# A change to a kernel

A Trainium2 kernel in raw Bass. Each change is traced through the code before it is run; then its result is given, and at the end why.

## The inputs

The reference program's inputs, by name, type and shape:

~~~text
x: float32 [8, 512, 256]
ctx_1024: float32 [8, 512, 256]
L0_attn_w_qkv: float32 [256, 768]
L0_attn_w_proj: float32 [256, 256]
L0_xattn_Wq: float32 [256, 256]
L0_xattn_bq: float32 [256]
L0_xattn_Wk: float32 [256, 256]
L0_xattn_bk: float32 [256]
L0_xattn_Wv: float32 [256, 256]
L0_xattn_bv: float32 [256]
L0_xattn_Wo: float32 [256, 256]
L0_xattn_bo: float32 [256]
L0_ffn_wqkv: float32 [2, 256, 1536]
L0_ffn_q_scale: float32 [2, 64]
L0_ffn_k_scale: float32 [2, 64]
L0_ffn_wo: float32 [2, 512, 256]
L0_ffn_ln_g: float32 [2, 256]
L0_ffn_ln_b: float32 [2, 256]
L0_ffn_w1: float32 [2, 256, 1364]
L0_ffn_b1: float32 [2, 1364]
L0_ffn_w2: float32 [2, 682, 256]
L0_ffn_b2: float32 [2, 256]
~~~

## The kernel

This version passes the check below. Parts that the changes do not touch are left out, as marked.

~~~python
from contextlib import ExitStack
import numpy as np
import concourse.bass as bass
from concourse import mybir
F32 = mybir.dt.float32
F32R = mybir.dt.float32r
BF16 = mybir.dt.bfloat16
ALU = mybir.AluOpType
ACT = mybir.ActivationFunctionType
AX = mybir.AxisListType.X
P = 128
S = 512
# ... lines 13 to 39 left out
CROSS_ORDER = (
# ... lines 41 to 51 left out
    (70, "heads_hi", (1, 0), -1), (71, "out_hi", (0,), 2), (72, "ot", (3,), 1), (73, "val_out", (0,), -1), (74, "val", (1,), -1),
# ... lines 53 to 55 left out
FIRST_BATCH = (
    ("tr", 0), ("tr_hi", 0), ("tr", 1), ("tr_hi", 1), ("tr_lo", 0), ("tr_lo", 1), ("rope", 0, 0), ("rope_out", 0, 0), ("mix", 0, 0),
    ("rope", 0, 1), ("rope_out", 0, 1), ("mix", 0, 1), ("rope", 1, 0), ("rope_out", 1, 0), ("mix_sum", 0, 0), ("heads_hi", 0, 0), ("mix_sum", 0, 1),
    ("rope", 1, 1), ("rope_out", 1, 1), ("heads_hi", 0, 1), ("heads_lo", 0, 0), ("heads_lo", 0, 1),
# ... lines 60 to 62 left out
LAST_STEP = (
# ... lines 64 to 68 left out
    (35, "proj", (NV - 3, 0)), (35, "res", (NV - 3, 0)), (35, "stats", (NV - 3, 0)), (35, "rstd", (NV - 3, 0)), (35, "norm", (NV - 3, 0)),
    (37, "proj", (NV - 3, 1)), (37, "res", (NV - 3, 1)), (37, "stats", (NV - 3, 1)), (37, "rstd", (NV - 3, 1)), (37, "norm", (NV - 3, 1)),
    (39, "scale", (NV - 2, 0)), (39, "scale", (NV - 2, 1)), (45, "out_hi", (NV - 2, 0)), (45, "out_lo", (NV - 2, 0)),
    (46, "out_hi", (NV - 2, 1)), (46, "out_lo", (NV - 2, 1)), (46, "add_bo", (NV - 1,)),
    (50, "proj", (NV - 2, 0)), (46, "res", (NV - 2, 0)), (46, "stats", (NV - 2, 0)), (46, "rstd", (NV - 2, 0)), (46, "norm", (NV - 2, 0)),
    (52, "proj", (NV - 2, 1)), (48, "res", (NV - 2, 1)), (48, "stats", (NV - 2, 1)), (48, "rstd", (NV - 2, 1)), (48, "norm", (NV - 2, 1)),
# ... lines 75 to 78 left out
LAST_BATCH = (
    (-3.146, "inv", ()), (-1.407, "inv_out", ()), (2.196, "spread", ()), (-0.509, "scale", (0,)), (-0.692, "out_hi", (0,)), (-0.177, "scale", (1,)),
    (0.068, "out_lo", (0,)), (-0.011, "out_hi", (1,)), (0.444, "out_lo", (1,)), (0.354, "res", (0,)), (0.923, "stats", (0,)), (1.38, "res", (1,)),
    (1.507, "stats", (1,)), (0.264, "proj", (0,)), (1.375, "rstd", (0,)), (1.431, "proj", (1,)), (2.256, "rstd", (1,)), (1.633, "norm_last", (0,)),
# ... lines 83 to 91 left out
def head_stages():
    out = []
    orders = [(range(0, NB), SELF_ORDER), (range(NB, NV), CROSS_ORDER)]
    lags = [k for _, order in orders for _, _, _, k in order]
# ... lines 96 to 98 left out
    last = {(kind,) + part for _, kind, part in LAST_STEP} | {(kind, NV - 1) + part for _, kind, part in LAST_BATCH} | set(LAST_HEADS)
    places = {}
    def put(step, place, stage):
        places.setdefault(96 * step + place, []).append(stage)
    for step in range(min(lags), NV + max(lags)):
        for batches, order in orders:
            for place, kind, part, k in order:
# ... lines 106 to 109 left out
                if vb == NB - 1 and (kind, part) == ("rope", (1, 1)):
# ... lines 111 to 113 left out
                if vb == NB - 1 and (kind, part) == ("val", (1,)):
# ... lines 115 to 121 left out
        if step == 3:
            put(step, 62, ("fold",))
    for slot, kind, part in LAST_STEP:
        put(NV - 1, 3 * slot + 2, (kind,) + part)
    for n in range(16 * min(lags), 16 * NV + LAG + 1):
        for half in range(2):
            slot = 2 * n + half
            for i in range(2):
                a, b = n, n - LAG
                both = [("score", b // 16, b // 4 % 4, b % 4, half, i), ("amax", a // 16, 4 * (a // 4 % 4) + 2 * i + 1 - half, a % 4)]
                out += [s for s in (both if half == 0 else both[::-1]) if 0 <= s[1] < NV]
                out += places.pop(3 * slot + i, ())
            if half and 0 <= n - LAG - 1 < 16 * NV:
                p = n - LAG - 1
                out.append(("pv", p // 16, p // 4 % 4, p % 4))
# ... lines 137 to 140 left out
WINDOW_ORDER = (
    ("wmax", 0, 0), ("wmax", 1, 0), ("wexp", 3, 1), ("wtr", 0, 0), ("wqn", 1, -1), ("wqkt", 0, -1), ("wtrh", 1, 0), ("wtr", 1, 0), ("wqkt", 1, -1),
    ("wqkl", 1, -1), ("wqkl", 0, -1), ("wqkh", 1, -1), ("wscale", 1, 1), ("wadd", 0, -2), ("wqkh", 0, -1), ("wtrh", 0, 0), ("wrecip", 1, 1),
    ("wpv", 0, 2), ("wv", None, 0), ("wscale", 2, 1), ("wpv", 1, 2), ("chore_lo", None, 1), ("wtrl", 0, 0), ("wtrl", 1, 0), ("woh", None, 2),
    ("wscore", 1, 0), ("wqk", 0, -3), ("wscale", 3, 1), ("wsum", 1, -2), ("wpt", 0, 1), ("wexp", 0, 0), ("wexp", 1, 0), ("wptc", (0, 1), 1),
    ("wqk", 1, -3), ("wvo", 0, -1), ("wol", None, 2), ("wpt", 1, 1), ("wmax", 2, 0), ("wptc", (0, 0), 1), ("wadd", 1, -2), ("chore", None, -3),
    ("wsq", 0, -3), ("wmax", 3, 0), ("wrecip", 0, 0), ("wvo", 1, -1), ("wsum", 0, -3), ("wrot", 0, -3), ("wscale", 0, 0), ("wrot", 1, -3),
    ("wsq", 1, -3), ("wptc", (1, 0), 1), ("wscore", 0, -1), ("wres", None, 2), ("wptc", (1, 1), 1), ("wexp", 2, 0), ("wrn", None, -2),
)
def window_turn(kind, part, L, u):
    if kind == "wvo":
# ... lines 152 to 154 left out
        if part == 0 and 0 <= u < NU:
            return [("wval", L, u)]
# ... lines 157 to 164 left out
def window_stages(L, chores):
# ... lines 166 to 171 left out
    first = min(k for _, _, k in WINDOW_ORDER)
    last = max(k + (BEHIND if kind == "wvo" else 0) for kind, _, k in WINDOW_ORDER)
    for n in range(first + L, NU + last):
        for place, (kind, part, k) in enumerate(WINDOW_ORDER):
            u = n - k
            while seam and seam[0][0] <= n + (place + 0.5) / len(WINDOW_ORDER):
                out.append(seam.pop(0)[1])
            if kind in ("wtr", "wtrh", "wtrl"):
                if n >= 0 and n % 4 == 0 and n // 4 + 1 < NB:
                    out.append((kind, L, n // 4 + 1, part))
            elif kind == "chore":
                if chores:
                    held.append(chores.pop(0))
                    out += held[-1][0]
            elif kind == "chore_lo":
# ... lines 187 to 190 left out
    out += [stage for _, stage in seam]
# ... lines 192 to 196 left out
def window_first(L):
    return [("wzero", L)] + [(kind, L, 0, half) for kind in ("wtr", "wtrh", "wtrl") for half in range(2)]
def window_fill(L):
    first = min(k for _, _, k in WINDOW_ORDER)
    return [s for kind, part, k in WINDOW_ORDER if k == first and kind not in ("wtr", "wtrh", "wtrl") for s in window_turn(kind, part, L, 0)]
# ... lines 202 to 209 left out
def mlp_stages(L, chores):
    out = [("mout", L, 2), ("mshift", L, 2)]
    for n in range(NB + 2):
        if n == NB:
            out += [("mpart", L, NB - 1, i) for i in range(4)]
        for slot, kind, part, k in MLP_ORDER:
            b = n - k
            if b < 0 or b >= NB:
                continue
            if L == 0 and kind in ("fstat", "frstd", "fnorm", "fstore", "yload", "mres"):
                continue
            if not (kind == "mup" and b == 0 and part[0] < 5 or kind in ("mnorm", "mtr") and b == 1):
                out.append((kind, L, b) + part)
            if L == 0 and kind == "mtail" and b == NB - 1:
                out += window_first(1) + window_fill(1)
# ... lines 225 to 230 stand in the diff
    out += [("load_rot", 1), ("rot", 1)]
    out += mlp_stages(0, [[("load_qkv", 1, 2 * k), ("load_qkv", 1, 2 * k + 1)] for k in range(5)] + [[("split_qkv", 1, k)] for k in range(10)])
    out += [("load_mlp", 1)]
    out += window_stages(1, 3 * [([], [])] + [([("split_mlp", 1, k)], [("split_mlp_lo", 1, k)]) for k in range(14)])
    out += mlp_stages(1, [])
    return out
CROSSED = ("rope", "bias1", "val", "proj", "tr",)
WHOLE = {"rope": 4, "tr": 2}
BANKS = (
    "01245670124567012456701567204156720417204516720451672045617204526417051407514027514620754126075406715240657412067541026754176451"
    "76405176240516742051602156021756024175620147562107456120745612704561270465217046714067145067125460175246014267051420617542601745"
    "26017621076214076251407261540724570245760245176025471602574610275461027564102756412057641267142671042675012476051247152640715246"
# ... lines 243 to 258 left out
def bank_turns(stages):
    turns, n, fills = {}, [0] * 8, [0] * 8
    banks = iter(BANKS)
    def use(key, bank, counted=1):
        n[bank] += 1
        fills[bank] += counted
        turns[key] = (bank, n[bank], fills[bank])
    for s in stages:
        kind, a = s[0], s[1:]
        if s in (("proj", NV - 1, 0), ("proj", NV - 1, 1)):
            use(s, 3)
        elif kind in CROSSED and not (kind in WHOLE and a[0] == 0):
            for k in range(2 if a[-1] == 0 else 0):
                use(s[:-1] + (k,), int(next(banks)))
        elif kind == "maxtr" and len(a) == 3:
            if a[2] == 0:
# ... lines 275 to 280 stand in the diff
        elif kind == "wqk":
            for part in range(2 if a[2] == 0 else 0):
                use(("wqk",) + a[:2] + (part,), part)
        elif kind == "wqkt":
            for part in range(2 if a[2] == 0 else 0):
                use(("wqkt",) + a[:2] + (part,), part)
        elif kind == "wvo":
            if a[2] == 0:
                use(("wval",) + a[:2], 2)
                use(("wout", a[0], a[1] - BEHIND), 3)
        elif kind == "wval":
            use(s, 2)
        elif kind == "wscore":
            for h in range(2):
                use(s + (h,), 4 + h)
        elif kind == "wpt":
            for r in range(2):
                use(s + (r,), 6 + r)
        elif kind == "wpv" and a[2] == 1:
            use(("wo", a[0], a[1]), 3, 0)
        elif kind == "wout":
            use(s, 3)
        elif kind == "mtr":
            use(s, (6 if a[1] else 4) + a[2])
        elif kind == "mup":
            if a[2] < 5:
                use(("gate",) + a, (1, 3 if a[1] else 5)[a[2] % 2])
            use(s, 2 * (a[2] % 2))
        elif kind == "mpart":
            use(("mdown",) + a, 4 + a[2])
        elif kind == "mdown" and a[1] < NB - 1:
            use(s, 4 + a[2] % 2)
    return turns
def last_maxima(vb, half):
    last = {TURNS["amax", vb, h, q][0]: (h, q) for g in range(2 * half, 2 * half + 2) for q in range(4) for h in (4 * g + 1, 4 * g + 3, 4 * g, 4 * g + 2)}
    return last.values()
def places(stages):
    n = {}
    out = {}
# ... lines 320 to 326 stand in the diff
    [f"filled{k}" for k in range(8)] + [f"drained{k}" for k in range(8)] +
    ["ident", "minus_half", "ones_v", "ones", "clear_first", "clear_second", "u_tail", "tab", "bq", "bvo"] +
    [f"x_in{b}" for b in range(NB)] + [f"w_in{k}" for k in range(8)] + [f"x2_out{b}" for b in range(NB)] +
    ["w_hi", "w_lo", "x_hi", "ctx_in", "ctx_lo", "turned", "rope_sum", "heads_hi", "heads_lo", "max_parts", "negmax_in", "pv",
     "ot", "ot_out0", "ot_out1", "oc_in", "sums_in", "recip_rows", "recip_out", "recip_in", "oc_scaled", "oc_hi", "oc_lo", "stats", "mean_var", "var_eps", "rstd", "normed", "normed_last", "x_bo"] +
    [f"rows{s}{t}" for s in range(2) for t in range(2)] +
    [f"crossed_{k}" for k in ("rope", "bias1", "val", "proj", "tr", "wtr", "wqk", "wqkt", "wvo")] +
    ["mask_in", "qks_in", "rot_in", "rot", "cols_in", "u_ones", "xt_zero", "xt_hi"] +
    [f"qkv_in{k}" for k in range(5)] + [f"mlp_in{k}" for k in range(7)] + ["qkv_hi", "qkv_lo", "mlp_hi", "mlp_lo"] +
    ["sq", "q_sumsq", "k_sumsq", "sumsq_max", "rnorm", "q_roped", "k_roped", "k_normed", "qkt_hi", "masked", "expd", "wpv", "recip", "p_scaled", "p_scaled_act", "o_hi"] +
    ["xd_zero", "xs_in0", "xs_in1", "mstats", "mmean", "mvar", "mrstd", "hn", "ht_hi", "ht_lo", "gate5", "u_hi", "u_lo", "y_in", "x_res",
     "fstats", "fmean", "fvar", "frstd", "fnormed", "out"]
)
def build(nc, t):
    with ExitStack() as ctx:
        sem = {n: ctx.enter_context(nc.semaphore("s_" + n)) for n in SEMS}
        PS = ctx.enter_context(nc.psum_tensor("PS", [P, 8, 512], F32))
        X = ctx.enter_context(nc.sbuf_tensor("X", [P, NB, 4, D], F32))
        ident = ctx.enter_context(nc.sbuf_tensor("ident", [P, P], F32))
        mhalf = ctx.enter_context(nc.sbuf_tensor("mhalf", [P, 16], F32))
        def aliases(*tensors):
            with ExitStack() as c:
                return [c.enter_context(nc.sbuf_tensor(*a)) for a in tensors]
# ... lines 350 to 422 left out
        def filled(*stage):
            bank, _, n = TURNS[stage]
            return sem[f"filled{bank}"], n
        def drained(*stage):
            bank, n, _ = TURNS[stage]
            return sem[f"drained{bank}"], n
        def vacant(e, *stage):
            bank, n, _ = TURNS[stage]
# ... lines 431 to 433 left out
        def fills(*stage):
            return sem[f"filled{TURNS[stage][0]}"]
        def drains(*stage):
            return sem[f"drained{TURNS[stage][0]}"]
# ... lines 438 to 482 left out
        def tensor(pe):
            def tr(vb, half):
                if vb < NB:
                    if vb == 0:
                        pe.wait_ge(sem["ident"], 16)
# ... lines 488 to 490 left out
                if vb == 0:
                    bank = vacant(pe, "tr", vb, half)
                    for i in range(4):
                        m = pe.transpose(PS[:, bank, i * P:(i + 1) * P], X[:, vb, i, half * P:(half + 1) * P], ident[:])
                    m.then_inc(fills("tr", vb, half), 1)
# ... lines 496 to 501 left out
                for i in range(4):
                    for r, rows in enumerate(HALVES):
                        k = half ^ r
                        m = pe.transpose(PS[:, TURNS["tr", vb, k][0], i * P + 64 * r:i * P + 64 * r + 64], X[rows, vb % NB, i, k * P:(k + 1) * P], ident[rows, rows])
                        if i == 3:
                            m.then_inc(fills("tr", vb, k) if half else sem["crossed_tr"], 1)
# ... lines 508 to 514 left out
            def project_rows(kind, vb, qk, step):
                if step:
                    crossed(kind, vb, qk, 1)
                for kc in range(2):
                    for n, (a, b) in enumerate(((0, 0), (0, 1), (1, 0))):
                        for r, rows in enumerate(HALVES):
# ... lines 521 to 523 left out
                            if last:
                                m.then_inc(fills(kind, vb, qk, tile) if step else sem["crossed_" + kind], 1)
            def weights_ready(kind, j):
                pe.wait_ge(sem["w_lo"], n_weight(kind, j, 1))
            def rope(vb, qk, tile):
                pe.wait_ge(*drained("tr", vb, 0))
                pe.wait_ge(*drained("tr", vb, 1))
                weights_ready(0, qk)
                if vb == 0:
                    bank = vacant(pe, "rope", vb, qk, tile)
                    project(vb, qk, tile, qk, bank).then_inc(fills("rope", vb, qk, tile), 1)
# ... lines 535 to 538 left out
                project_rows("rope", vb, qk, tile)
            def bias1(vb, qk, tile):
                if qk:
                    pe.wait_ge(sem["ctx_lo"], 2 * (vb - NB) + 2)
                else:
                    pe.wait_ge(*drained("tr", vb, 0))
                    pe.wait_ge(*drained("tr", vb, 1))
# ... lines 546 to 549 left out
                project_rows("bias1", vb, qk, tile)
            def val(vb, step):
# ... lines 552 to 557 left out
                for i in range(2):
                    for kc in range(2):
                        for n, (a, b) in enumerate(((0, 0), (0, 1), (1, 0))):
                            for r, rows in enumerate(HALVES):
# ... lines 562 to 565 left out
                                if last:
                                    m.then_inc(fills("val", vb, half) if step else sem["crossed_val"], 1)
            def fold():
# ... lines 569 to 574 left out
                m.then_inc(fills("fold"), 1)
            def amax(vb, h, qt):
# ... lines 577 to 579 left out
                pe.matmul(PS[:, bank, :], QS[rows, s, h // 2, qt * P:(qt + 1) * P], KS[rows, s, h // 2, :],
                          start=True, stop=True).then_inc(fills("amax", vb, h, qt), 1)
            def maxtr(vb, half):
# ... lines 583 to 586 left out
                m.then_inc(fills("maxtr", vb, half), 1)
            def score(vb, g, kt, half, i):
# ... lines 589 to 592 left out
                pe.matmul(PS[:, bank, :], KS[rows, s, pair, kt * P:(kt + 1) * P], QS[rows, s, pair, :],
                          start=True, stop=True).then_inc(fills("score", vb, g, kt, half, i), 1)
            def pv(vb, g, kt):
                if g == 0 and kt == 0:
# ... lines 597 to 599 left out
                    pe.wait_ge(*drained("val", vb, 0))
                    pe.wait_ge(*drained("val", vb, 1))
                for half in range(2):
                    for i in range(2):
                        pe.wait_ge(*drained("score", vb, g, kt, half, i))
# ... lines 605 to 609 left out
                m.then_inc(sem["pv"], 1)
            def project_out_rows(vb, step):
# ... lines 612 to 617 left out
                for i in range(2):
                    for kc in range(2):
                        for n, (a, b) in enumerate(((0, 0), (0, 1), (1, 0))):
                            for r, rows in enumerate(HALVES):
# ... lines 622 to 625 left out
                                if last:
                                    m.then_inc(fills("proj", vb, half) if step else sem["crossed_proj"], 1)
            def proj(vb, half):
# ... lines 629 to 634 left out
                bank = vacant(pe, "proj", vb, half)
# ... lines 636 to 640 left out
                m.then_inc(fills("proj", vb, half), 1)
            def wtr(L, b, half):
                if L:
                    pe.wait_ge(*drained("mdown", 0, b, 3))
                elif b < NB - 1:
# ... lines 646 to 648 left out
                if half == 0:
                    for k in range(2):
                        vacant(pe, "wtr", L, b, k)
                else:
                    crossed("wtr", L, b, 1)
                for i in range(4):
                    for r, rows in enumerate(HALVES):
                        k = half ^ r
                        m = pe.transpose(PS[:, TURNS["wtr", L, b, k][0], i * P + 64 * r:i * P + 64 * r + 64], X[rows, b, i, k * P:(k + 1) * P], ident[rows, rows])
                        if i == 3:
                            m.then_inc(fills("wtr", L, b, k) if half else sem["crossed_wtr"], 1)
            def turned(L, b):
                pe.wait_ge(*drained("wtr", L, b, 0))
                pe.wait_ge(*drained("wtr", L, b, 1))
            def wqk(L, u, step):
                b, i = divmod(u, 4)
                if step:
                    crossed("wqk", L, u, 1)
                else:
# ... lines 668 to 672 left out
                    for part in range(2):
                        vacant(pe, "wqk", L, u, part)
                for kc in range(2):
                    for n, (x, w) in enumerate(((0, 0), (0, 1), (1, 0))):
                        for r, rows in enumerate(HALVES):
# ... lines 678 to 680 left out
                            if last:
                                m.then_inc(fills("wqk", L, u, part) if step else sem["crossed_wqk"], 1)
            def wval(L, u):
# ... lines 684 to 686 left out
                vacant(pe, "wval", L, u)
# ... lines 688 to 690 left out
                m.then_inc(fills("wval", L, u), 1)
            def wvo(L, u, step):
                b, i = divmod(u, 4)
                o = u - BEHIND
                if step:
                    crossed("wvo", L, u, 1)
                else:
                    if o == 0:
                        pe.wait_ge(sem["qkv_lo"], 10 * L + 10)
                    vacant(pe, "wval", L, u)
# ... lines 701 to 705 left out
                for k in range(12):
                    for r, rows in enumerate(HALVES):
                        if step == r:
# ... lines 709 to 711 left out
                            done = fills("wval", L, u)
                        else:
                            c, x, w = outputs[k]
                            m = pe.matmul(PS[:, 3, 0:D], OTr[rows, x, c], WOF[rows, c, w], start=step == k == 0, stop=step == 1 and k == 11)
                            done = fills("wout", L, o)
                        if k == 11:
                            m.then_inc(done if step else sem["crossed_wvo"], 1)
            def wqkt(L, u, step):
                if step:
                    crossed("wqkt", L, u, 1)
                else:
                    pe.wait_ge(sem["q_roped"], tile(L, u))
                    pe.wait_ge(sem["k_normed"], tile(L, u))
                    for part in range(2):
                        vacant(pe, "wqkt", L, u, part)
                for c in range(4):
                    for r, rows in enumerate(HALVES):
                        part = step ^ r
                        m = pe.transpose(PS[:, part, c * P + 64 * r:c * P + 64 * r + 64], RA[rows, u % 2, part, c * P:(c + 1) * P], ident[rows, rows])
                        if c == 3:
                            m.then_inc(fills("wqkt", L, u, part) if step else sem["crossed_wqkt"], 1)
            def wscore(L, u, g):
                i = u % 4
                k0 = 0 if i else P
                if g == 0:
                    pe.wait_ge(*drained("wqkt", L, u, 0))
                    pe.wait_ge(*drained("wqkt", L, u, 1))
                for h in range(2):
                    vacant(pe, "wscore", L, u, g, h)
                keys = slice((i - 1) * P if i else 0, (i + 1) * P)
                for m in range(2):
                    hp = 2 * g + m
                    for n, (q, k) in enumerate(((0, 0), (0, 1), (1, 0))):
                        for h, rows in enumerate(HALVES):
                            last = pe.matmul(PS[:, 4 + h, 256 * m + k0:256 * m + 256], QN[rows, u % 2, q, hp], kT[rows, hp, k, keys], start=n == 0, stop=n == 2)
                            if m == 1 and n == 2:
                                last.then_inc(fills("wscore", L, u, g, h), 1)
            def wpt(L, u, g):
# ... lines 750 to 752 left out
                for r in range(2):
                    vacant(pe, "wpt", L, u, g, r)
                for hh in range(4):
                    for j in js:
                        for r, rows in enumerate(HALVES):
                            at = 64 * (2 * hh + j)
                            m = pe.transpose(PS[:, 6 + r, at:at + 64], PB[rows, u % 2, 4 * g + hh, j * P:(j + 1) * P], ident[rows, rows])
                            if hh == 3 and j == 1:
                                m.then_inc(fills("wpt", L, u, g, r), 1)
            def wpv(L, u, g):
                i = u % 4
                js = (0, 1) if i else (1,)
                pe.wait_ge(*drained("wval", L, u))
                if g == 0:
                    vacant(pe, "wo", L, u)
                for r in range(2):
                    pe.wait_ge(*drained("wpt", L, u, g, r))
# ... lines 770 to 775 left out
                m.then_inc(sem["wpv"], 1)
            def wout(L, u):
# ... lines 778 to 783 left out
                m.then_inc(fills("wout", L, u), 1)
            def mtr(L, b, half):
                pe.wait_ge(sem["hn"], 2 * (NB * L + b) + half + 1)
                bank = vacant(pe, "mtr", L, b, half)
                for i in range(4):
                    m = pe.transpose(PS[:, bank, i * P:(i + 1) * P], HN[:, b % 2, i, half * P:(half + 1) * P], ident[:])
                m.then_inc(fills("mtr", L, b, half), 1)
            def up_group(L, b, w, bank):
                for kc in range(2):
                    m = terms(PS[:, bank, :], [W1[:, kc, k, w * P:(w + 1) * P] for k in range(2)],
                              [HT[:, b % 2, kc, k] for k in range(2)], pe, kc == 0, kc == 1)
                return m
            def mup(L, b, c):
                if c == 0:
                    if b == 0:
                        pe.wait_ge(sem["mlp_lo"], 14 * L + 14)
                    pe.wait_ge(sem["ht_lo"], 2 * (NB * L + b) + 2)
                if c < 5:
                    bank = vacant(pe, "gate", L, b, c)
# ... lines 803 to 808 stand in the diff
                bank = vacant(pe, "mdown", L, b, i)
                for c in range(5):
                    terms(PS[:, bank, 0:D], [UR[b % 2][:, c, k, i * P:(i + 1) * P] for k in range(2)],
                          [W2[:, c, k] for k in range(2)], pe, c == 0, False)
            def mdown(L, b, i):
                if b < NB - 1:
                    mpart(L, b, i)
                if i == 0:
                    pe.wait_ge(sem["u_tail"], NB * L + b + 1)
# ... lines 818 to 824 stand in the diff
                    does[s[0]](*s[1:])
        def scalar(act):
            def split_w(kind, j):
                for kc in range(2):
                    raw, hi, _ = weight_source(kind, j, kc)
                    act.wait_ge(sem[f"w_in{2 * j + kc}"], 16 * (kind + 1))
                    act.copy(hi, raw).then_inc(sem["w_hi"], 1)
            def tr_hi(vb, half):
                act.wait_ge(*filled("tr", vb, half))
                if vb and half == 0:
                    act.wait_ge(*filled("val", vb - 1, 0))
                    act.wait_ge(*filled("val", vb - 1, 1))
                act.copy(xT[:, half, 0], PS[:, TURNS["tr", vb, half][0], :]).then_inc(sem["x_hi"], 1)
            def ctx_hi(vb, kc):
                act.wait_ge(sem["ctx_in"], 16 * (vb - NB + 1))
                for tile in range(2):
                    act.wait_ge(*filled("bias1", vb, 0, tile))
                act.copy(xT[:, kc, 0], tab[:, kc]).then_inc(sem["x_hi"], 1)
            def rope_out(vb, qk, tile):
                act.wait_ge(*filled("rope", vb, qk, tile))
                if vb:
                    act.wait_ge(sem["heads_lo"], n_split(vb - 1, qk, tile))
                act.activation(TM[:, qk, 2 * tile], PS[:, TURNS["rope", vb, qk, tile][0], :], ACT.Copy, scale=1.0 if qk else 0.25).then_inc(
                    drains("rope", vb, qk, tile), 1)
            def bias1_out(vb, qk, tile):
                if vb == NB:
                    act.wait_ge(sem["bq"], 16)
                act.wait_ge(*filled("bias1", vb, qk, tile))
                act.wait_ge(sem["heads_lo"], n_split(vb - 1, qk, tile))
                act.activation(TM[:, qk, tile], PS[:, TURNS["bias1", vb, qk, tile][0], :], ACT.Identity,
                               bias=bq[:, 2 * qk + tile:2 * qk + tile + 1]).then_inc(drains("bias1", vb, qk, tile), 1)
            def heads_hi(vb, qk, tile):
# ... lines 857 to 859 left out
                else:
                    act.wait_ge(*drained("bias1", vb, qk, tile))
# ... lines 862 to 864 left out
            def val_out(vb, half):
                if vb == 0:
                    act.wait_ge(sem["ones_v"], 1)
                if vb >= 2 and half == 0:
                    act.wait_ge(sem["pv"], 16 * (vb - 1))
                act.wait_ge(*filled("val", vb, half))
                src = PS[:, TURNS["val", vb, half][0], :].rearrange("p (t h d) -> p t h d", t=2, d=16)
                for i in range(2):
                    m = act.copy(VP[:, vb % 2, 2 * half + i, :, 0:16], src[:, i])
                m.then_inc(drains("val", vb, half), 1)
            def negmax(vb, half):
                act.wait_ge(*filled("maxtr", vb, half))
                if vb or half:
                    act.wait_ge(sem["negmax_in"], 16 * (2 * vb + half))
                act.activation(NM[0:16], PS[0:16, TURNS["maxtr", vb, half][0], :], ACT.Copy, scale=-1.0).then_inc(drains("maxtr", vb, half), 1)
            def score(vb, g, kt, half, i):
                act.wait_ge(*filled("score", vb, g, kt, half, i))
                n = 16 * vb + 4 * g + kt
                if n >= 2 and half == 0 and i == 0:
                    act.wait_ge(sem["pv"], n - 1)
                act.activation(PT[:, kt % 2, 2 * i + half], PS[:, TURNS["score", vb, g, kt, half, i][0], :], ACT.Exp).then_inc(
                    drains("score", vb, g, kt, half, i), 1)
            def ot(vb, g):
                act.wait_ge(sem["pv"], 16 * vb + 4 * g + 4)
# ... lines 889 to 894 left out
            def split_qkv(L, k):
                if L:
                    hi, _, raw, _ = qkv_source(k)
                    act.wait_ge(sem[f"qkv_in{k // 2}"], 32 * (L + 1))
                    act.copy(hi, raw).then_inc(sem["qkv_hi"], 1)
            def split_mlp(L, k):
                hi, _, raw, _ = mlp_source(k)
                act.wait_ge(sem[f"mlp_in{k // 2}"], 32 * (L + 1))
                act.copy(hi, raw).then_inc(sem["mlp_hi"], 1)
            def wtrh(L, b, half):
                act.wait_ge(*filled("wtr", L, b, half))
                if b >= 2:
                    act.wait_ge(*filled("wval", L, 4 * (b - 2) + 3))
                elif L:
                    act.wait_ge(*filled("mtr", 0, NB - 1, 1))
                act.copy(XT[:, b % 2, half, 0, half:half + S], PS[:, TURNS["wtr", L, b, half][0], :]).then_inc(sem["xt_hi"], 1)
            def wsq(L, u, part):
                act.wait_ge(*filled("wqk", L, u, part))
                if part:
                    act.wait_ge(sem["q_sumsq"], tile(L, u))
                elif tile(L, u) > 1:
                    act.wait_ge(sem["k_sumsq"], tile(L, u) - 1)
                act.activation(SQ[:], PS[:, part, :], ACT.Square).then_inc(sem["sq"], 1)
            def wv(L, u):
                act.wait_ge(*filled("wval", L, u))
                if u >= 3:
                    act.wait_ge(sem["wpv"], nth("wpv", L, u - 3, 1))
                act.copy(V[:, u % 4], PS[:, 2, :]).then_inc(drains("wval", L, u), 1)
            def wqkh(L, u, part):
                act.wait_ge(*filled("wqkt", L, u, part))
                src = PS[:, part, :].rearrange("p (c t) -> p c t", t=P)
                if u >= 2 + part:
                    for h in range(2):
                        act.wait_ge(*filled("wscore", L, u - 2 - part, 1, h))
                act.copy(natural(u, part)[0], src).then_inc(sem["qkt_hi"], 1)
            def wexp(L, u, hp):
                k0 = 0 if u % 4 else P
                if hp % 2:
                    act.wait_ge(*drained("wscore", L, u, hp // 2, 1))
# ... lines 934 to 941 left out
            def wptc(L, u, g, r):
                src = PS[:, 6 + r, :].rearrange("p (m b q) -> p m b q", m=2, b=4)
                dst = PTB[:, 2 * g:2 * g + 2, :, 64 * r:64 * r + 64]
                act.wait_ge(*filled("wpt", L, u, g, r))
                if u:
                    act.wait_ge(sem["wpv"], nth("wpv", L, u - 1, g))
                if u % 4:
                    act.copy(dst, src).then_inc(drains("wpt", L, u, g, r), 1)
                else:
                    for m in range(2):
                        c = act.copy(dst[:, m, 1:4:2], src[:, m, 1:4:2])
                    c.then_inc(drains("wpt", L, u, g, r), 1)
# ... lines 954 to 961 left out
            def woh(L, u):
                act.wait_ge(sem["wpv"], nth("wpv", L, u, 1))
# ... lines 964 to 966 left out
            def mtr(L, b, half):
                bank, n = TURNS["mtr", L, b, half][0], 2 * (NB * L + b) + half
# ... lines 969 to 979 left out
            def mup(L, b, c):
                q, n = c % 2, P if c < 5 else 62
                if c < 5:
                    act.wait_ge(*filled("gate", L, b, c))
                    gate, bias, done = PS[:, TURNS["gate", L, b, c][0], :], cols[:, L, 5 + c:6 + c], drains("gate", L, b, c)
# ... lines 985 to 989 left out
                elif b:
# ... lines 991 to 1003 left out
            does = dict(wscale=wscale, split_w=split_w, tr_hi=tr_hi, ctx_hi=ctx_hi, rope_out=rope_out, bias1_out=bias1_out, heads_hi=heads_hi, val_out=val_out,
# ... lines 1005 to 1009 left out
        def vector(dve):
# ... lines 1011 to 1021 left out
            def tr_lo(vb, half):
                bank = TURNS["tr", vb, half][0]
                dve.wait_ge(sem["x_hi"], n_xhi(vb, half))
                dve.tensor_tensor(xT[:, half, 1], PS[:, bank, :], f(xT[:, half, 0]), ALU.subtract).then_inc(drains("tr", vb, half), 1)
            def mix(vb, qk, tile):
                if vb == 0:
# ... lines 1028 to 1030 left out
                    dve.wait_ge(*drained("rope", vb, qk, tile))
# ... lines 1032 to 1047 left out
            def amax(vb, h, qt):
                dve.wait_ge(*filled("amax", vb, h, qt))
                c = 4 * (h % 2) + h % 8 // 2
                dve.tensor_reduce(MX[:, vb % 2, h // 8, qt, c:c + 1], PS[:, TURNS["amax", vb, h, qt][0], :], AX, ALU.max).then_inc(
                    drains("amax", vb, h, qt), 1)
            def fold():
                dve.wait_ge(*filled("fold"))
                dve.tensor_tensor(bb[:, 1], PS[:, TURNS["fold",][0], 0:D], bb[:, 1], ALU.add).then_inc(drains("fold"), 1)
# ... lines 1056 to 1060 left out
            def res(vb, half):
                b = vb % NB
                xx = X[:, b, 2 * half:2 * half + 2]
                dve.wait_ge(*filled("proj", vb, half))
                if vb >= NB:
                    dve.wait_ge(sem["x_bo"], vb - NB + 1)
                dve.tensor_tensor(xx, PS[:, TURNS["proj", vb, half][0], :].rearrange("p (t d) -> p t d", t=2), xx, ALU.add).then_inc(
                    drains("proj", vb, half), 1)
            def stats(vb, half):
                n, T = 2 * vb + half, LNT[:, half]
                dve.wait_ge(*drained("proj", vb, half))
# ... lines 1072 to 1092 left out
            def split_qkv(L, k):
                if L == 0:
                    hi, lo, raw, _ = qkv_source(k)
# ... lines 1096 to 1099 left out
            def wzero(L):
                if L:
                    dve.wait_ge(*filled("mtr", 0, NB - 1, 1))
                else:
                    dve.wait_ge(sem["pv"], 16 * NV)
                dve.memset(f(XT[:, :, 1, :, 0:1]), 0.0).then_inc(sem["xt_zero"], 1)
            def wtrl(L, b, half):
                dve.wait_ge(sem["xt_hi"], nth("wtrh", L, b, half))
                hi, lo = (XT[:, b % 2, half, k, half:half + S] for k in range(2))
                dve.tensor_tensor(lo, PS[:, TURNS["wtr", L, b, half][0], :], f(hi), ALU.subtract).then_inc(drains("wtr", L, b, half), 1)
            def wrot(L, u, part):
# ... lines 1111 to 1116 left out
                if u >= 2:
                    dve.wait_ge(*filled("wqkt", L, u - 2, part))
# ... lines 1119 to 1125 left out
                m.then_inc(drains("wqk", L, u, part), 1)
# ... lines 1127 to 1129 left out
            def wadd(L, u, part):
                if part:
                    dve.wait_ge(*drained("wqk", L, u, 1))
                    dve.tensor_tensor(RA[:, u % 2, 1], RA[:, u % 2, 1], RB[:, 1], ALU.add).then_inc(sem["k_roped"], 1)
            def wqkl(L, u, part):
# ... lines 1135 to 1138 left out
                m.then_inc(drains("wqkt", L, u, part), 1)
            def wmax(L, u, hp):
                k0 = 0 if u % 4 else P
                g, m = divmod(hp, 2)
                if m == 0:
                    for h in range(2):
                        dve.wait_ge(*filled("wscore", L, u, g, h))
                    if u >= 2:
                        for r in range(2):
                            dve.wait_ge(*filled("wpt", L, u - 2, g, r))
# ... lines 1149 to 1152 left out
                for h in range(2):
                    hh = 2 * hp + h
                    done = drains("wscore", L, u, g, h) if m else sem["masked"]
# ... lines 1156 to 1188 left out
            def mnorm(L, b, half):
                s = b % 2
                T = ST[:, s]
                if half == 0:
                    dve.wait_ge(sem["mrstd"], NB * L + b + 1)
                    if b == 1:
                        dve.wait_ge(*filled("wval", L, NU - 1))
# ... lines 1196 to 1215 left out
            def split_mlp_lo(L, k):
                if k == 13:
                    hi, lo, raw, _ = mlp_source(k)
# ... lines 1219 to 1222 left out
            def mones(L):
                dve.wait_ge(sem["wpv"], nth("wpv", L, NU - 1, 1))
# ... lines 1225 to 1256 left out
            does = dict(begin=begin, split_w=split_w, tr_lo=tr_lo, mix=mix, mix_sum=mix_sum, heads_lo=heads_lo, amax=amax, fold=fold, inv=inv, res=res, stats=stats, norm_last=norm_last, rot=rotations, split_qkv=split_qkv, wzero=wzero,
# ... lines 1258 to 1262 left out
        def gpsimd(pool):
# ... lines 1264 to 1274 left out
            def mix(vb, qk, tile):
# ... lines 1276 to 1280 left out
                pool.wait_ge(*drained("rope", vb, qk, tile))
# ... lines 1282 to 1302 left out
            def maxrows(vb, half):
                src = MX[:, vb % 2, half].rearrange("p q (r n) -> p q r n", r=2)
                hi, lo = (MB[:, half, :, :, k] for k in range(2))
                for h, qt in last_maxima(vb, half):
                    pool.wait_ge(*drained("amax", vb, h, qt))
                if vb:
                    pool.wait_ge(*filled("maxtr", vb - 1, half))
# ... lines 1310 to 1343 left out
            def add_bo(vb):
                if vb == NB:
                    pool.wait_ge(*drained("fold"))
                for half in range(2):
                    pool.wait_ge(*filled("tr", vb, half))
# ... lines 1349 to 1351 left out
            def split_qkv(L, k):
                if L:
                    hi, lo, raw, _ = qkv_source(k)
                    pool.wait_ge(sem["qkv_hi"], 10 + k + 1)
                    pool.tensor_tensor(lo, raw, f(hi), ALU.subtract).then_inc(sem["qkv_lo"], 1)
            def split_mlp_lo(L, k):
                if k < 13:
                    hi, lo, raw, _ = mlp_source(k)
# ... lines 1360 to 1368 left out
            def wadd(L, u, part):
                if part == 0:
                    pool.wait_ge(*drained("wqk", L, u, 0))
# ... lines 1372 to 1418 left out
            does = dict(begin=begin, split_w=split_w, mix=mix, mix_sum=mix_sum, heads_lo=heads_lo, ctx_lo=ctx_lo, maxrows=maxrows, scale=scale,
# ... lines 1420 to 1424 left out
        def sync(sp):
            def load_x(b):
                sp.dma_start(X[:, b], t["x"][b].rearrange("(t p) d -> p t d", p=P)).then_inc(sem[f"x_in{b}"], 16)
            def begin():
                sp.dma_start(ident[:], t["c_ident"]).then_inc(sem["ident"], 16)
                load_x(0)
            def load_w(kind, j):
                if kind == 1 and j == 0:
                    for tile in range(2):
                        sp.wait_ge(*filled("rope", NB - 1, 1, tile))
                if kind == 1 and j == 2:
                    for half in range(2):
                        sp.wait_ge(*filled("val", NB - 1, half))
                for kc in range(2):
                    raw = weight_source(kind, j, kc)[0]
                    sp.dma_start(raw, t[f"{'sx'[kind]}_{'qkvo'[j]}"][kc * P:(kc + 1) * P, :]).then_inc(sem[f"w_in{2 * j + kc}"], 16)
# ... lines 1441 to 1465 left out
            def stack(vb, half):
                s = vb % 2
                sp.wait_ge(sem["heads_lo"], 4 * vb + 4 if vb < NB else 4 * vb + 3 + half)
                if vb >= 2:
                    sp.wait_ge(*filled("score", vb - 2, 2 * half + 1, 3, 1, 1))
# ... lines 1471 to 1475 left out
            def negmax_out(vb, half):
                sp.wait_ge(*drained("maxtr", vb, half))
# ... lines 1478 to 1503 left out
            def spread(vb):
                sp.wait_ge(sem["recip_out"], 16 * (vb + 1))
                if vb:
                    for half in range(2):
                        sp.wait_ge(*filled("proj", vb - 1, half))
# ... lines 1509 to 1512 left out
            def load_qkv(L, piece):
# ... lines 1514 to 1518 left out
                for k in range(10) if piece is None else (piece,):
                    _, _, raw, src = qkv_source(k)
                    sp.dma_start(raw, src(L)).then_inc(sem[f"qkv_in{k // 2}"], 16)
            def load_mlp(L):
# ... lines 1523 to 1526 left out
                for k in range(14):
                    _, _, raw, src = mlp_source(k)
                    sp.dma_start(raw, src(L)).then_inc(sem[f"mlp_in{k // 2}"], 16)
            def load_consts():
                for half in range(2):
                    sp.wait_ge(*filled("val", NV - 1, half))
# ... lines 1533 to 1538 left out
            def load_rot(L):
                if L:
                    for part in range(2):
                        sp.wait_ge(*drained("wqk", 0, NU - 1, part))
# ... lines 1543 to 1551 left out
            def mshift(L, b):
                s = b % 2
                if b < 2:
                    sp.wait_ge(*filled("wval", L, NU - 5))
# ... lines 1556 to 1565 left out
            does = dict(begin=begin, load_w=load_w, loads=loads, load_x=load_x, load_bias=load_bias, stack_first=stack_first, load_ctx=load_ctx, stack=stack, negmax_out=negmax_out, ot_out=ot_out, collect=collect,
# ... lines 1567 to 1663 left out
~~~

## The check

Each version is built for the chip and then run in the instruction-level simulator with its race detector on. The run must end, and the outputs must be finite and agree with the reference within bounds. A version can fail by a data race, a semaphore race, a deadlock, NaN or inf, wrong values, a read of memory that it has not written, or a refusal by the build. The simulator fills memory that was never written with NaN and refuses most reads of bytes that still belong to an earlier tile.

## Change 1, to the kernel above

~~~diff
--- before.py
+++ after.py
@@ -225,6 +225,26 @@
             if kind == "mup" and slot % 2 and chores:
                 out += chores.pop(0)
     return out
+WARM = {
+    ("rope", 0, 0, 0): (7, 10),
+    ("val", 0, 0): (4, 18),
+    ("amax", 0, 1, 0): (6, 6),
+    ("wqk", 0, 1, 0): (3, 12),
+    ("wqkt", 0, 0, 0): (3, 13),
+    ("wqk", 0, 2, 0): (3, 6),
+    ("wqkt", 0, 1, 0): (3, 4),
+    ("wqk", 1, 2, 0): (3, 13),
+    ("wqkt", 1, 1, 0): (3, 13),
+    ("wqk", 1, 3, 0): (3, 6),
+    ("wqk", 0, 0, 0): (3, 10),
+}
+def warmed(stages):
+    out = []
+    for s in stages:
+        if s in WARM:
+            out.append(("warm",) + s)
+        out.append(s)
+    return out
 def all_stages():
     out = [("begin",), ("load_w", 0, 0), ("load_w", 0, 1), ("loads",), ("load_w", 0, 2), ("load_w", 0, 3), ("load_x", 1), ("split_w", 0, 0), ("split_w", 0, 1)] + head_stages() + list(LAST_HEADS) + window_first(0)
     out += window_stages(0, 8 * [([], [])] + [([("split_mlp", 0, k)], [("split_mlp_lo", 0, k)]) for k in range(14)])
@@ -275,6 +295,9 @@
                 use(s[:-1], int(next(banks)))
         elif kind in ("tr", "rope", "bias1", "val", "maxtr", "proj", "amax", "fold", "score"):
             use(s, int(next(banks)))
+        elif kind == "warm":
+            bank = WARM[s[1:]][0]
+            turns[s] = (bank, n[bank], fills[bank])
         elif kind == "wtr":
             for half in range(2 if a[2] == 0 else 0):
                 use(("wtr",) + a[:2] + (half,), (6 if a[1] else 0) + half)
@@ -320,7 +343,7 @@
     for s in stages:
         n[s[0]] = out[s] = n.get(s[0], 0) + 1
     return out
-STAGES = all_stages()
+STAGES = warmed(all_stages())
 PLACES = places(STAGES)
 TURNS = bank_turns(STAGES)
 SEMS = (
@@ -803,6 +826,12 @@
                     up_group(L, b, 5 + c, bank).then_inc(fills("gate", L, b, c), 1)
                 bank = vacant(pe, "mup", L, b, c)
                 up_group(L, b, c if c < 5 else 10, bank).then_inc(fills("mup", L, b, c), 1)
+            def warm(*before):
+                bank, n, _ = TURNS[("warm",) + before]
+                if n:
+                    pe.wait_ge(sem[f"drained{bank}"], n)
+                for k in range(WARM[before][1]):
+                    pe.transpose(PS[:, bank, 0:P], ident[:], ident[:])
             def mpart(L, b, i):
                 if i == 0:
                     pe.wait_ge(sem["u_lo"], 5 * (NB * L + b) + 5)
@@ -818,7 +847,7 @@
                 bank = TURNS["mdown", L, b, i][0]
                 m = pe.matmul(PS[:, bank, 0:D], UR[b % 2][:, 5, 0, i * P:(i + 1) * P], W2[:, 5, 1], start=False, stop=True)
                 m.then_inc(fills("mdown", L, b, i), 1)
-            does = dict(wvo=wvo, tr=tr, rope=rope, bias1=bias1, val=val, fold=fold, amax=amax, maxtr=maxtr, score=score, pv=pv, proj=proj, wtr=wtr, wqk=wqk, wval=wval, wqkt=wqkt, wscore=wscore, wpt=wpt, wpv=wpv,
+            does = dict(warm=warm, wvo=wvo, tr=tr, rope=rope, bias1=bias1, val=val, fold=fold, amax=amax, maxtr=maxtr, score=score, pv=pv, proj=proj, wtr=wtr, wqk=wqk, wval=wval, wqkt=wqkt, wscore=wscore, wpt=wpt, wpv=wpv,
                         wout=wout, mtr=mtr, mup=mup, mpart=mpart, mdown=mdown)
             for s in STAGES:
                 if s[0] in does:
~~~

### Trace

1. The hunks, in order.
   - `WARM` and `warmed`: eleven keys, each with a bank and a count. `("warm",) + s` goes in front of the stage. Banks 7, 4 and 6 are used once each, bank 3 eight times.
   - `bank_turns`: a warm stage records `(bank, n[bank], fills[bank])` and counts no use.
   - `STAGES = warmed(all_stages())`: every queue walks the longer list, and only the tensor queue has a `warm` entry.
   - `warm`: waits `drained{bank}` at `n` if `n` is nonzero, then transposes `ident` into `PS[:, bank, 0:P]`, 10, 18, 6, 12, 13, 6, 4, 13, 13, 6 or 10 times. No increment.
   - `does`: adds `warm`.

2. Is the new instruction legal? `pe.transpose(PS[:, bank, 0:P], ident[:], ident[:])` has F32 operands of 128 by 128 and an output of 512 bytes in one bank. `tr` at `vb == 0` has the same form and writes 128-column pieces. Before `("rope", 0, 0, 0)`, `FIRST_BATCH` places `("tr", 0)`, which does `pe.wait_ge(sem["ident"], 16)` on the same queue. So `ident` has landed, and `wqkt` still uses it much later. Legal, and no unwritten read.

3. Do the missing increments upset counts? `use` is not called for a warm stage, so `n` and `fills` of later turns stay as before, and `filled{bank}` is raised only by real stages. No semaphore value moves.

4. Do leftover values or written bits harm the next group? The next writer is TensorE itself, and per the Trainium skill's PSUM page, MATMULs complete in program order, with `first_mm` clearing the bits over the bank. `wvo` shows `start=step == k == 0` for the output group. The lines of `wpv` that set its flags are left out, but in steady state it follows a `wout` group that leaves the same columns written.

5. Warm before `("rope", 0, 0, 0)`, bank 7. The bank string starts 0, 1, 2, 4, 5, 6, 7. Both `tr` of batch 0 come first and take 0 and 1, so `n[7]` is 0. Nothing has touched the bank and a missing wait is harmless.

6. Warms before `val` (bank 4) and the first `amax` (bank 6). The four whole `rope` turns take the string on through 2, 4, 5, 6 if nothing else sits between them. Then the waits are for `rope_out` drains on ScalarE, which need no later TensorE stage. Could a bank-4 turn be `tr` of batch 1, whose `tr_hi` waits for `val(0)`? That would be a cycle, but `SELF_ORDER` is left out and no printed line suggests it.

7. Could a bank-3 warm fall inside an open group? `wpv` counts its turn only at `a[2] == 1` while it writes from `g == 0`. In `WINDOW_ORDER` only `wv` and `wscale` stand between `("wpv", 0, 2)` and `("wpv", 1, 2)`. `wqk` 0 and `wqkt` 0 also stand outside `wvo` 0 to `wvo` 1. No accumulation is split.

8. Warms of `L = 1`: `("wqk", 1, 2, 0)`, `("wqkt", 1, 1, 0)`, `("wqk", 1, 3, 0)`. They come from `window_stages(1)`, after `mlp_stages(0, ...)`. By then bank 3 has had `wo`, `wout` and `gate` turns, so `n` is large, and the wait covers every `wol`, `wres` and `mup` drain. All of those belong to earlier stages, so there is neither a cycle nor an overwrite.

9. Warms of `L = 0` in bank 3: what is `n[3]` there? No digit 3 appears in the printed bank strings. The head part counts a bank-3 turn only for `("proj", NV - 1, 0)` and `("proj", NV - 1, 1)`. Those come from `LAST_BATCH` at 0.264 and 1.431. `window_stages` pops `seam` entries by comparing with `n + (place + 0.5) / len(WINDOW_ORDER)`, and the `LAST_BATCH` times from -3.146 up fit that scale. The lines that build `seam` are left out.

10. On that scale `wqk` with offset -3 stands a little under halfway through the list. For `u = 0`, `n = -3`, about -2.5; for `u = 1`, about -1.5; for `u = 2`, about -0.5. `wqkt` at offset -1 falls near -0.9 for `u = 0` and near 0.1 for `u = 1`. All five precede 0.264, so `n[3]` is 0 and `if n:` skips the wait.

11. Who else uses bank 3 then? `pv` accumulates in PSUM for the whole head part, raises `sem["pv"]` and takes no turn. Its bank line is left out, but bank 3 is the only one kept out of the rotation. Its reader is ScalarE's `ot`, which starts at `act.wait_ge(sem["pv"], 16 * vb + 4 * g + 4)`. The last `ot(NV - 1, 3)` reads after the last `pv`. `drained3` does not cover that read.

12. Is the first warm ordered after that `ot` by something else? Before `("warm", "wqk", 0, 0, 0)` TensorE runs `wtr(0, 0, 0)` and `wtr(0, 0, 1)`. These wait for the vacancy of banks 0 and 1, for their own `crossed_wtr`, and for left-out lines guarding `X` block 0. Score drains precede the last `pv`, and so precede `ot`. `wqk`'s own waits come inside `wqk`, after the warm. The old `proj(NV - 1, 0)` was safe since its input passes through `ot`, the DMAs and `scale`; the warm has no such chain.

13. The other four are better off. `wqk(0, 0, 0)` needs the turned block, thus `wtrl`, thus ScalarE's `wtrh(0, 0)`. That comes from `window_first(0)`, after the heads in ScalarE's order, so the last `ot` has likely been passed by then. The suspicion stands for the first warm alone.

14. What would the overlap do? Ten transposes write columns 0 to 127 on all 128 partitions of bank 3 while ScalarE may still read it. The skill's PSUM page calls a TensorE write with a ScalarE access in one bank and quadrant a collision, with nothing arbitrating.

15. Weighing. The counts, the operands and the `L = 1` warms hold. The warm ahead of `("wqk", 0, 0, 0)` is expected to reach bank 3 with no wait while the last attention sums may still be being read: an unordered write after read, which a race detector reports even where timing is kind. The forecast is a data race; the left-out bank of `pv` and the seam lines are what could overturn it.

Verdict before the run: it fails with a data race (chance of passing: 30 in 100).

### Result

The version failed with a data race.

~~~text
PsumBankConflict: PSUM bank conflict (core 0): PE WRITE(PS) and the earlier Activation READ(PS) both use PSUM bank 3, partitions 0-31, and nothing orders them: the earlier instruction is Activation instruction #1406 and engine PE is only synchronized with Activation instructions through #1405.
Prior Instruction I-29776 : ACT TensorCopy wait:S[s_ot_out1]>=496 out=[dt.float32@OT_set+512:[[1024, 128], [1, 512]]] in=[dt.float32@PS_set+1536:[[4096, 128], [1, 512]]]  update:S[s_ot]++1
Current Instruction I-11606 :  PE Matmult out=[dt.float32@PS_set+1536:[[4096, 128], [1, 128]]] in=[dt.float32@ident_set:[[128, 128], [1, 128]], dt.float32@ident_set:[[128, 128], [1, 128]]] start_tensor_calc=True stop_tensor_calc=True is_transpose=True tile_size=(128, 128) tile_position=(0, 0) 
~~~

## Trying a fix

Steps 11 and 12 found it: Activation #1406 is an `ot` read of all 512 columns of bank 3, it raises `s_ot`, and PE is synchronized only through #1405. `drained3` cannot cover it. A warm with `n` of 0 there needs the last `ot`, count `4 * NV`.

~~~diff
--- before.py
+++ after.py
@@ -831,4 +831,6 @@
                 if n:
                     pe.wait_ge(sem[f"drained{bank}"], n)
+                elif bank == 3:
+                    pe.wait_ge(sem["ot"], 4 * NV)
                 for k in range(WARM[before][1]):
                     pe.transpose(PS[:, bank, 0:P], ident[:], ident[:])
~~~

Each `ot` likely raises `ot` once, so `4 * NV` is its final value and the transposes then follow every read of `pv` results in bank 3. A wrong count would deadlock or leave the race. The last `ot` needs only earlier `pv` stages and earlier copies out, so no cycle is expected. Warms with nonzero `n` keep `drained3`. The remaining risk is a later warm that this stop hid. Chance of passing: 88 in 100.

The patched version passed the check.

The run confirms that ordering bank 3's unturned warms behind `ot` at `4 * NV` ends the conflict without a deadlock; it was not run on a chip. That is a cure and keeps all eleven warms. One increment per `ot` rested on left-out lines. The first warm can no longer overlap the last attention copy. The same wait in the other four layer-0 warms repeats what the first has already met, and was not tested alone.

## Why change 1 failed

The rule is the message's and the Trainium skill's PSUM page's: accesses of two engines to one bank and quadrant must be ordered. A drain count need not give that order for uses that `bank_turns` does not count, and gives none where it is still zero and the wait is skipped.

Before the change, the next writer of bank 3 after the last `pv` was `("proj", NV - 1, 0)`. By the trace's reading its input comes through `ot`, the DMAs and `scale`, so it needed no drain count. The lines of that chain are left out; that the first version passes shows only that some order was there. The warm reads only `ident` and has no such chain.

On a chip an overlap raises `PSUM_COLLISION`, and the sums could be overwritten before they are read; not run there.

The trace in hindsight. Step 11 decided it: `pv` fills bank 3 without a turn, so "`drained3` does not cover that read"; step 10's `n[3]` = 0 and step 12's missing chain complete it. Recounted: `WINDOW_ORDER` has 56 entries, so the five layer-0 warms fall at about -2.53, -1.53, -0.90, -0.53 and 0.10, all before 0.264.

Steps 9, 11 and 12 rested on left-out lines: the seam, `pv`'s bank, and the waits of `wtr`. The message settles the bank that `ot` reads and the missing order; it does not name the warm, and that it is the first one in bank 3 is the trace's reading. Steps 6 and 8, on the rotation and layer-1 warms, were hedged or leaned on unprinted drains; the patched version keeps those warms and passes. Step 13's claim that the other four are better off was not run alone, since the patched version makes them wait too.

To carry over. When filler TensorE writes are added to a PSUM bank and guarded by a per-bank drain counter, check for users of that bank that the counter does not count, and for a wait that is skipped because the count is still zero.
